# A change to a kernel

A Trainium2 kernel in raw Bass. Each change is traced through the code before it is run; then its result is given, and at the end why.

## The inputs

From the reference program:

~~~python
kernel_name = 'mk_adaln_d2_jaxref_r8_d8c63c'
~~~

The reference program's inputs, by name, type and shape:

~~~text
L0_attn_x: float32 [16, 256, 128]
L0_attn_Wattn: float32 [128, 384]
L0_attn_battn: float32 [384]
L0_attn_Wproj: float32 [128, 128]
L0_attn_bproj: float32 [128]
L0_attn_embk: float32 [128, 8]
L0_attn_embv: float32 [128, 8]
L0_ffn_gate_w: float32 [128, 8]
L0_ffn_c_fc: float32 [8, 128, 512]
L0_ffn_fc_bias: float32 [8, 1, 512]
L0_ffn_c_proj: float32 [8, 512, 128]
L0_ffn_proj_bias: float32 [8, 1, 128]
L0_c: float32 [16, 128]
L0_wmod: float32 [128, 768]
L1_attn_wq: float32 [128, 128]
L1_attn_bq: float32 [128]
L1_attn_wk: float32 [128, 128]
L1_attn_bk: float32 [128]
L1_attn_wv: float32 [128, 128]
L1_attn_bv: float32 [128]
L1_attn_wo: float32 [128, 128]
L1_attn_bo: float32 [128]
L1_attn_wi1: float32 [64, 128]
L1_attn_bi1: float32 [64]
L1_attn_wi2: float32 [1, 64]
L1_attn_bi2: float32 [1]
L1_ffn_Wr: float32 [128, 8]
L1_ffn_br: float32 [8]
L1_ffn_Wi: float32 [8, 128, 512]
L1_ffn_bi: float32 [8, 512]
L1_ffn_Wg: float32 [8, 128, 512]
L1_ffn_bg: float32 [8, 512]
L1_ffn_Wo: float32 [8, 512, 128]
L1_ffn_bo: float32 [8, 128]
L1_ffn_gamma: float32 [8, 128]
L1_ffn_beta: float32 [8, 128]
L1_c: float32 [16, 128]
L1_wmod: float32 [128, 768]
~~~

## The kernel

This version passes the check below. Parts that the changes do not touch are left out, as marked.

~~~python
from contextlib import ExitStack
import concourse.bass as bass
from concourse import mybir
ALU = mybir.AluOpType
ACT = mybir.ActivationFunctionType
AX = mybir.AxisListType
F32 = mybir.dt.float32
I32 = mybir.dt.int32
U32 = mybir.dt.uint32
BF16 = mybir.dt.bfloat16
P = 128
B, T, C, H = 16, 256, 128, 16
HD = C // H
NTOK = B * T
NT = NTOK // P
CH = 512
NCH = NTOK // CH
# ... lines 18 to 22 left out
TB = 8
TILES = T // TB
HALVES = 2 * B
E = 8
def view(ap, offset, dims):
    return bass.AP(ap.tensor, ap.offset + offset, [list(ap.ap[0])] + dims)
def wait(eng, sem, value):
    if isinstance(value, int) and value <= 0:
        return
    eng.wait_ge(sem, value)
def phase_semaphore(nc, k, name):
    sem = nc.alloc_semaphore(name)
    k.semaphores.append(sem)
    return sem
# ... lines 37 to 41 left out
class Chain:
    def __init__(self, eng, sem):
        self.eng, self.sem, self.n = eng, sem, 0
    def __call__(self, ins):
        self.n += 1
        ins.then_inc(self.sem, 1)
        self.eng.wait_ge(self.sem, self.n)
def norm_phase(nc, k, name, layer, which, beside, r=None):
    shift_i, scale_i = 3 * which, 3 * which + 1
    with ExitStack() as ctx:
        def sb(n, s, dt=F32):
            return ctx.enter_context(nc.sbuf_tensor(n + name, s, dt))
        def sem(n):
            return phase_semaphore(nc, k, n + name)
# ... lines 56 to 67 left out
        back, h_ready = sem("back"), sem("h_ready")
        block = ctx.enter_context(nc.Block())
# ... lines 70 to 174 left out
def spread(sp, a, b, paced=None):
# ... lines 176 to 192 left out
def open_phase(nc, d, k, a):
    with ExitStack() as ctx:
        def sb(n, s, dt=F32):
            return ctx.enter_context(nc.sbuf_tensor(n, s, dt))
        def sem(n):
            return phase_semaphore(nc, k, n)
# ... lines 199 to 218 left out
        x_in = [sem(f"x_in{i}") for i in range(NCH)]
        cond_in, w_in, emb_in, line_out, table_in = (sem(n) for n in ("cond_in", "w_in0", "emb_in", "line_out", "table_in"))
        wmod_in = [sem(f"wmod_in{l}") for l in range(2)]
        ident_ready, iota_ready = sem("ident_ready"), sem("iota_ready")
        pool_step, dve_step = sem("pool_step0"), sem("dve_step0")
# ... lines 224 to 226 left out
        rstd_ready, shift_ready, norm_done, back, h_ready = (sem(n) for n in ("rstd_ready0", "shift_ready0", "norm_done0", "back0", "h_ready0"))
# ... lines 228 to 232 left out
        block = ctx.enter_context(nc.Block())
        EARLY = 4
        @block.sync
        def _(sp):
# ... lines 237 to 266 left out
            for t in range(2 * TB):
                at = 2 * TB - 1 - t
# ... lines 269 to 281 left out
        def _(pool):
            step = Chain(pool, pool_step)
            step(pool.memset(k.ident[:, :], 0.0))
            pool.affine_select(out=k.ident[:, :], in_=k.ident[:, :], compare_op=ALU.not_equal, fill=1.0, base=0,
                               pattern=[[-1, P]], channel_multiplier=1).then_inc(ident_ready, 1)
# ... lines 287 to 290 left out
            pool.affine_select(out=flip[:, :], in_=flip[:, :], compare_op=ALU.not_equal, fill=1.0, base=1 - P,
                               pattern=[[1, P]], channel_multiplier=1).then_inc(flip_ready, 1)
# ... lines 293 to 295 left out
            def band(out, pattern, width):
                step(pool.affine_select(out=out, in_=out, compare_op=ALU.is_ge, fill=0.0, base=0,
                                        pattern=pattern, channel_multiplier=1))
                step(pool.affine_select(out=out, in_=out, compare_op=ALU.is_ge, fill=0.0, base=width - 1,
                                        pattern=[[-s, n] for s, n in pattern], channel_multiplier=-1))
# ... lines 301 to 308 left out
            for p in range(4):
                q = view(a.head_rows[QUADRANT * p:QUADRANT * (p + 1), 0, :], 0, [[HD, 4], [1, HD]])
                step(pool.affine_select(out=q, in_=q, compare_op=ALU.is_ge, fill=0.0, base=0,
                                        pattern=[[-TB, 4], [0, HD]], channel_multiplier=1))
                step(pool.affine_select(out=q, in_=q, compare_op=ALU.is_ge, fill=0.0, base=TB - 1,
                                        pattern=[[TB, 4], [0, HD]], channel_multiplier=-1))
            step(pool.memset(a.own_query[:, :, :], 0.0))
            for p in range(4):
                for h in range(4):
                    q = a.own_query[QUADRANT * p:QUADRANT * (p + 1), p, :]
                    step(pool.affine_select(out=q, in_=q, compare_op=ALU.not_equal, fill=1.0, base=-TB * h,
                                            pattern=[[-1, TB]], channel_multiplier=1))
            step(pool.memset(a.query_ones[:, :, :, :], 0.0))
            for p in range(4):
                q = a.query_ones[QUADRANT * p:QUADRANT * (p + 1), :, :, :]
                step(pool.affine_select(out=q, in_=q, compare_op=ALU.not_equal, fill=1.0, base=0,
                                        pattern=[[-TB, 4], [0, 4], [-1, TB]], channel_multiplier=1))
# ... lines 326 to 328 left out
            step(pool.affine_select(out=own, in_=own, compare_op=ALU.is_ge, fill=0.0, base=-3 * HD,
                                    pattern=[[-4 * HD, 4], [HD, 4]], channel_multiplier=1))
            step(pool.affine_select(out=own, in_=own, compare_op=ALU.is_ge, fill=0.0, base=4 * HD - 1,
                                    pattern=[[4 * HD, 4], [-HD, 4]], channel_multiplier=-1))
            step(pool.memset(a.fold[:, :, :], 0.0))
            m = view(a.fold[:, 0, :], 0, [[5 * HD, 4], [1, HD]])
            for r in range(P // HD):
                step(pool.affine_select(out=m, in_=m, compare_op=ALU.not_equal, fill=1.0, base=-HD * r,
                                        pattern=[[0, 4], [-1, HD]], channel_multiplier=1))
# ... lines 338 to 352 left out
        def _(pe):
            def rows_in(n):
# ... lines 355 to 545 left out
def rel_attention_phase(nc, k, a):
    with ExitStack() as ctx:
        def sb(n, s, dt=F32):
            return ctx.enter_context(nc.sbuf_tensor(n, s, dt))
        def sem(n):
            return phase_semaphore(nc, k, n)
# ... lines 552 to 568 left out
        inv_copied, y_ready, projd, gated, added = (sem(n) for n in ("inv_copied", "y_ready", "projd", "gated", "added"))
        summed, inv_ready, inv_spread, inv_turned = (sem(n) for n in ("summed", "inv_ready", "inv_spread", "inv_turned"))
        folded = sem("folded")
        block = ctx.enter_context(nc.Block())
        PAIRS = NP * B
        STEPS = PAIRS + NP + 1
        def exists(m):
            return 0 <= m < PAIRS
# ... lines 577 to 604 left out
        def _(sp):
            for b in range(2, B):
                if b % 2 == 0:
                    sp.wait_ge(a.q_out[b // 2], 16)
                sp.wait_ge(a.rel_ready, b - 1)
                spread(sp, a, b, score)
# ... lines 611 to 658 left out
        def _(pe):
            def scores(m):
# ... lines 661 to 674 left out
                for s in range(2):
                    for hp in range(2):
                        for i in range(4):
                            for z in range(2):
                                tile = 4 * (2 * j + s) + i
                                near = slice(max(0, TB * tile - NREL), TB * (tile + 1))
                                at = T + TB * z - TB * tile
# ... lines 682 to 782 left out
        def _(dve):
# ... lines 784 to 798 left out
            def normalize(b):
# ... lines 800 to 803 left out
                dve.tensor_tensor(y_T[:, b % 2, :], ps_y[:, 0, :], inv_y[:, :], ALU.mult).then_inc(y_ready, 1)
# ... lines 805 to 818 left out
        def _(act):
# ... lines 820 to 836 left out
            def gate(b):
                act.wait_ge(projd, b + 1)
                wait(act, added, b - 1)
                act.activation(upd[:, b % 2, :], ps_y[:, 0, :], ACT.Identity, scale=k.mod[:, 0, 2, b:b + 1],
                               bias=a.gate_bias[:, b:b + 1]).then_inc(gated, 1)
# ... lines 842 to 854 left out
KEPT = max(1, int(T * 0.3))
def sparse_loads(sp, d, a):
    def column(name, n):
        return d[name].rearrange("(p o) -> p o", o=1)[0:n, :]
    for i, name in enumerate(("wq", "wk", "wv", "wo")):
        sp.dma_start(a.w_rows[:, i, :], d["L1_attn_" + name]).then_inc(a.w_in, 16)
    sp.dma_start(a.wi1_rows[:, :], d["L1_attn_wi1"]).then_inc(a.w_in, 16)
    sp.dma_start(a.bq[:, :], column("L1_attn_bq", P), allow_slow_non_contiguous=True).then_inc(a.w_in, 16)
    sp.dma_start(a.bo[:, :], column("L1_attn_bo", P), allow_slow_non_contiguous=True).then_inc(a.w_in, 16)
    sp.dma_start(a.bi1[:, :], column("L1_attn_bi1", C // 2), allow_slow_non_contiguous=True).then_inc(a.w_in, 16)
    sp.dma_start(a.wi2[:, :], d["L1_attn_wi2"].rearrange("o p -> p o"), allow_slow_non_contiguous=True).then_inc(a.w_in, 16)
    sp.dma_start(a.bi2[:, :], bass.AP(d["L1_attn_bi2"].tensor, 0, [[0, P], [1, 1]]),
                 allow_slow_non_contiguous=True).then_inc(a.w_in, 16)
    for i, name in enumerate(("bk", "bv")):
        sp.dma_start(a.bkv[:, i * C:(i + 1) * C],
# ... lines 870 to 875 stand in the diff
            return ctx.enter_context(nc.sbuf_tensor(n, s, dt))
        def sem(n):
            return phase_semaphore(nc, k, n)
# ... lines 879 to 885 stand in the diff
        stats = sb("stats1", [P, NT, 6])
        moments = sb("moments1", [P, NT, 2])
        std, rstd, shift = sb("std1", [P, NT]), sb("rstd1", [P, NT]), sb("shift1", [P, NT])
        normed = sb("normed1", [P, 2, CH])
# ... lines 890 to 892 left out
        imp_col = sb("imp_col", [P, NT])
# ... lines 894 to 897 left out
        ps_q = ctx.enter_context(nc.psum_tensor("ps_q1", [P, CH], F32))
        ps_kv = ctx.enter_context(nc.psum_tensor("ps_kv1", [P, CH], F32))
        ps_i = ctx.enter_context(nc.psum_tensor("ps_i1", [P, CH], F32))
        ps_col = ctx.enter_context(nc.psum_tensor("ps_col1", [P, CH], F32))
# ... lines 902 to 909 stand in the diff
        block = ctx.enter_context(nc.Block())
# ... lines 911 to 935 stand in the diff
                pe.wait_ge(both_ready, 4 * (n + 1))
                wait(pe, added, n)
                for j in range(4):
                    m = pe.transpose(ps_c[:, j * P:(j + 1) * P], both[:, n % 2, j, :], k.ident[:, :])
# ... lines 940 to 947 left out
            def to_columns(n):
                pe.wait_ge(norm_done, n + 1)
                wait(pe, h_ready, n)
                for j in range(4):
                    m = pe.transpose(ps_out[:, j * P:(j + 1) * P], normed[:, n % 2, j * P:(j + 1) * P], k.ident[:, :])
                m.then_inc(back, 1)
            def hidden(n):
                pe.wait_ge(h_ready, n + 1)
# ... lines 956 to 978 left out
            pe.transpose(ps_kv[:, 0:C // 2], a.wi1_rows[:, :], k.ident[0:C // 2, 0:C // 2]).then_inc(w_turned, 1)
            for i in range(STEPS):
                if i == 3:
                    pe.wait_ge(w_copied, 3)
                    pe.wait_ge(wi2_ready, 1)
# ... lines 984 to 996 left out
                    combine(i)
                if chunk(i - 3):
                    keys_values(i - 3, 1)
# ... lines 1000 to 1006 stand in the diff
                    act.activation(part[:, n % 3, j, :], got[:, 0, t, :], ACT.Copy, scale=r.weight[:, t:t + 1]).then_inc(part_ready, 1)
            def deviation(n):
                act.wait_ge(var_ready, n + 1)
                act.activation(std[:, 4 * n:4 * n + 4], moments[:, 4 * n:4 * n + 4, 1], ACT.Sqrt,
                               bias=k.eps[:, 0:1]).then_inc(std_ready, 1)
            def normalize(n):
                act.wait_ge(shift_ready, n + 1)
                wait(act, back, n - 1)
# ... lines 1015 to 1019 left out
            def modulate(n):
                act.wait_ge(back, n + 1)
# ... lines 1022 to 1026 left out
                m.then_inc(h_ready, 1)
# ... lines 1028 to 1038 left out
            act.wait_ge(w_turned, 1)
            act.activation(w_T[:, :], ps_q[:, 0:3 * C], ACT.Copy).then_inc(w_copied, 1)
            act.activation(a.wo_T[:, :], ps_q[:, 3 * C:4 * C], ACT.Copy).then_inc(w_copied, 1)
            act.activation(wi1_T[:, :], ps_kv[:, 0:C // 2], ACT.Copy).then_inc(w_copied, 1)
# ... lines 1043 to 1059 left out
        def _(dve):
# ... lines 1061 to 1093 left out
                u = 2 * n + g
                dve.wait_ge(kv_ready, u + 1)
                dve.tensor_tensor(a.kv[:, 2 * u:2 * u + 2, :], ps_kv[:, :].rearrange("p (j c) -> p j c", j=2),
                                  view(a.bkv[:, :], 0, [[0, 2], [1, 2 * C]]), ALU.add).then_inc(kv_copied, 1)
# ... lines 1098 to 1104 stand in the diff
                dve.nop(nofuse=True)
                for j in range(4):
                    t = 4 * n + j
                    m = dve.scalar_tensor_tensor(out=compared[:, j, :], in0=imp_row[:, t // 2 * T:(t // 2 + 1) * T],
                                                 scalar=imp_col[:, t:t + 1], in1=before[:, t % 2, :],
                                                 op0=ALU.subtract, op1=ALU.is_gt, accum_out=a.rank[:, t:t + 1])
                m.then_inc(ranked, 1)
            dve.tensor_scalar(wi2_rep[:, :], k.ones[0:C // 2, :], a.wi2[:, 0:1], None, ALU.mult).then_inc(wi2_ready, 1)
            dve.tensor_scalar(a.gate_bias[:, :], k.mod[:, 1, 2, :], a.bo[:, 0:1], None, ALU.mult)
            dve.tensor_scalar(a.bq[:, :], a.bq[:, :], QK_SCALE, None, ALU.mult).then_inc(bq_ready, 1)
            dve.wait_ge(w_copied, 3)
# ... lines 1116 to 1135 left out
def flat_pieces():
    pieces = []
    for h in range(4):
        r = 0
        while r < KEPT:
            c, at = divmod(KEPT * h + r, P)
# ... lines 1142 to 1145 left out
def sparse_attention_phase(nc, k, a):
    with ExitStack() as ctx:
        def sb(n, s, dt=F32):
            return ctx.enter_context(nc.sbuf_tensor(n, s, dt))
        def sem(n):
            return phase_semaphore(nc, k, n)
# ... lines 1152 to 1169 left out
        y_done, inv_copied, y_ready, projd = (sem(n) for n in ("y_done1", "inv_copied1", "y_ready1", "projd1"))
        gated, added = sem("gated1"), sem("added1")
# ... lines 1172 to 1174 left out
        block = ctx.enter_context(nc.Block())
        k_at, v_at = 0, P
        ROUNDS = 2 * B
        def exists(m):
            return 0 <= m < ROUNDS
# ... lines 1180 to 1182 left out
        def _(sp):
            sp.wait_ge(values_clear, 1)
            for b in range(B):
                sp.wait_ge(v_ready, b + 1)
                wait(sp, gated, b - 2)
                for h, r, n, c, at in pieces:
                    sp.dma_start(view(v_flat[at:at + n, b % 3, c, :, :], HD * h, [[4 * HD, 4], [1, HD]]),
                                 view(v_rows[r:r + n, b % 2, :], HD * h, [[4 * HD, 4], [1, HD]])).then_inc(v_in[b % 2], 16)
# ... lines 1191 to 1363 left out
TOPK = 2
FF = 4 * C
FK = FF // P
CAPACITY = int(1.25 * NTOK * TOPK / E)
XS = 2 * P
MAXH = NTOK // P
SC = NTOK * TOPK // P + E - 1
PAIR_TILES = (SC - E) // 2
XTILES = PAIR_TILES + SC - 2 * PAIR_TILES
def halves(j):
    return 2 if j < PAIR_TILES else 1
def first_half(j):
    return 2 * min(j, PAIR_TILES) + max(j - PAIR_TILES, 0)
KT = TOPK * NT
def route_tables(nc, k, r, name, gate_w, gate_b, weights):
    r.w_in, r.const_ready, pool_step = (phase_semaphore(nc, k, n + name) for n in ("w_in", "const_ready", "pool_step"))
    r.rows_act, r.rows_dve, r.h_stored = (phase_semaphore(nc, k, n + name) for n in ("rows_act", "rows_dve", "h_stored"))
    r.tables_in, r.weights_in = phase_semaphore(nc, k, "tables_in" + name), phase_semaphore(nc, k, "weights_in" + name)
    r.loads = 16 if gate_b is None else 32
    def beside(block):
        @block.sync
        def _(sp):
            sp.dma_start(r.w[:, :], gate_w).then_inc(r.w_in, 16)
            if gate_b is not None:
                sp.dma_start(r.bias[:, :], bass.AP(gate_b.tensor, 0, [[0, P], [1, E]])).then_inc(r.w_in, 16)
            for f, (_, b) in enumerate(weights.fc):
                for g in range(FK):
                    sp.dma_start(r.fc_biases[:, :, f, g], b[:, g * P:(g + 1) * P].rearrange("e p -> p e"),
                                 allow_slow_non_contiguous=True).then_inc(r.tables_in, 16)
            for i, t in enumerate(weights.rows):
                sp.dma_start(r.out_rows[:, i, :, :], bass.AP(t.tensor, 0, [[0, P], [1, E * C]])).then_inc(r.tables_in, 16)
            for n in range(NCH):
                sp.wait_ge(r.rows_act, n + 1)
                sp.wait_ge(r.rows_dve, n + 1)
                sp.dma_start(k.h_dram.rearrange("(n p) c -> p n c", p=P)[:, 4 * n:4 * n + 4, :],
                             r.rows[:, 4 * n:4 * n + 4, 0:C]).then_inc(r.h_stored, 16)
        @block.gpsimd
        def _(pool):
            step = Chain(pool, pool_step)
            def count(out, pattern, base=0, channel_multiplier=0):
                step(pool.iota(out, pattern, base=base, channel_multiplier=channel_multiplier,
                               allow_small_or_imprecise_dtypes=True))
            step(pool.memset(r.later[:, :], 0.0))
            step(pool.affine_select(out=r.later[:, :], in_=r.later[:, :], compare_op=ALU.is_gt, fill=-1.0, base=0,
                                    pattern=[[1, P]], channel_multiplier=-1))
            count(r.prio[:, :], [[-1, E]], base=E)
            count(r.steps[:, :, :], [[0, E], [P, MAXH]])
            count(r.lane[:, :], [[1, P]])
            count(r.column[:, :], [[1, SC]])
            count(r.choice_id[:, :], [[P, KT]], base=1, channel_multiplier=1)
            count(r.slot_id[:, :], [[P, SC]], base=TOPK * NTOK + 1, channel_multiplier=1)
            count(r.tile_no[:, 0:PAIR_TILES, :], [[2, PAIR_TILES], [0, E]])
            count(r.tile_no[:, PAIR_TILES:XTILES, :], [[1, XTILES - PAIR_TILES], [0, E]], base=2 * PAIR_TILES)
            pool.sem_inc(r.const_ready, 1)
    return beside
GROUP = 8
def route_phase(nc, k, r, name, biased, capacity, weights):
    with ExitStack() as ctx:
        def sb(n, s, dt=F32):
            return ctx.enter_context(nc.sbuf_tensor(n + name, s, dt))
        def sem(n):
            return phase_semaphore(nc, k, n + name)
# ... lines 1426 to 1430 left out
        gap = sb("gap", [P, NT])
        upto = sb("upto", [P, KT, E])
        rank = sb("rank_e", [P, KT, E])
        ranked = sb("ranked_e", [P, KT, E])
        keep = sb("keep", [P, KT])
        need = sb("need", [P, E])
        pairs_i, odd_i = sb("pairs_i", [P, E], I32), sb("odd_i", [P, E], I32)
        pairs, odd = sb("pairs", [P, E]), sb("odd", [P, E])
        past, past_odd = sb("past", [P, E]), sb("past_odd", [P, E])
        bound, top_half = sb("bound", [P, E]), sb("top_half", [P, 1])
        start, last = sb("start", [P, E]), sb("last", [P, E])
        late = sb("late", [P, KT, E])
        past_all = sb("past_all", [P, XTILES])
# ... lines 1444 to 1450 stand in the diff
        column_hit = sb("column_hit", [P, 2 * GROUP, SC])
        owner_T = sb("owner_T", [SC, P])
        owner = sb("owner", [P, SC])
        token_f, second, free = sb("token_f", [P, SC]), sb("second", [P, SC]), sb("free", [P, SC])
# ... lines 1455 to 1462 left out
        block = ctx.enter_context(nc.Block())
        @block.sync
        def _(sp):
            if r.resident:
                for e in range(E):
                    for f, (w, _) in enumerate(weights.fc):
                        sp.dma_start(r.fc[:, e, f, :], w[e, :, :]).then_inc(r.weights_in, 16)
                    sp.dma_start(r.proj[:, e, :, :], weights.proj[e, :, :].rearrange("(f p) c -> p f c", p=P)).then_inc(r.weights_in, 16)
            sp.wait_ge(r.h_stored, 16 * NCH)
        @block.tensor
        def _(pe):
            pe.wait_ge(r.const_ready, 1)
            pe.wait_ge(hit_ready, 1)
            h = hit[:, :, :, :].rearrange("p c t e -> p (c t e)")
            pe.matmul(ps[:, 0, :], later[:, :], h, start=True, stop=False)
            pe.wait_ge(upto_ready, 1)
            pe.matmul(ps[:, 1, 0:E], k.ones[:, :], upto[:, KT - 1, :], start=True, stop=True).then_inc(total_ready, 1)
            pe.matmul(ps[:, 0, :], k.ones[:, :], upto[:, :, :].rearrange("p n e -> p (n e)"), start=False, stop=True).then_inc(rank_ready, 1)
            for n in range(KT):
                if n % GROUP == 0:
                    pe.wait_ge(lane_ready, n // GROUP + 1)
                pe.wait_ge(column_ready, n + 1)
                pe.matmul(ps[0:SC, 2, 0:P], column_hit[:, n % (2 * GROUP), :], lane_hit[:, n // GROUP % 2, n % GROUP, :],
                          start=n == 0, stop=n == KT - 1).then_inc(placed, 1)
            pe.wait_ge(owner_copied, 1)
            pe.transpose(ps[:, 0, 0:SC], owner_T[:, :], k.ident[0:SC, 0:SC]).then_inc(owner_turned, 1)
        @block.scalar
        def _(act):
            act.wait_ge(gap_ready, 1)
            act.activation(gap[:, :], gap[:, :], ACT.Exp).then_inc(exp_ready, 1)
            for n in range(KT):
                if n % GROUP == 0:
                    act.wait_ge(eq_ready, n // GROUP + 1)
                wait(act, placed, n - 2 * GROUP + 1)
                act.activation(column_hit[:, n % (2 * GROUP), :], column_eq[:, n // GROUP % 2, n % GROUP, :], ACT.Copy,
                               scale=choice_id[:, n:n + 1]).then_inc(column_ready, 1)
            act.wait_ge(placed, KT)
            act.activation(owner_T[:, :], ps[0:SC, 2, 0:P], ACT.Copy).then_inc(owner_copied, 1)
        @block.vector
        def _(dve):
# ... lines 1503 to 1507 left out
            dve.wait_ge(r.rows_act, NCH)
            dve.wait_ge(r.const_ready, 1)
            dve.wait_ge(r.w_in, r.loads)
# ... lines 1511 to 1564 left out
            for g in range(KT // GROUP):
                wait(dve, column_ready, GROUP * (g - 1))
                dve.tensor_tensor(column_eq[:, g % 2, :, :], view(column[:, :], 0, [[0, GROUP], [1, SC]]),
                                  view(part_f[:, 0, :], GROUP * g, [[1, GROUP], [0, SC]]), ALU.is_equal).then_inc(eq_ready, 1)
# ... lines 1569 to 1571 left out
            at = tile_no[:, :, :]
# ... lines 1573 to 1588 left out
            step(dve.tensor_scalar(r.token[:, :], token_f[:, :], 0.0, None, ALU.max))
            step(dve.scalar_tensor_tensor(out=free[:, :], in0=owner[:, :], scalar=0.0, in1=slot_id[:, :],
                                          op0=ALU.is_equal, op1=ALU.mult))
            step(dve.scalar_tensor_tensor(out=r.dest[:, :], in0=owner[:, :], scalar=-1.0, in1=free[:, :],
                                          op0=ALU.add, op1=ALU.add))
UNROLL = 4
ROWS = 8
LEAD = 2
def choice_rows(sp, k, r, n):
    for c in range(TOPK):
# ... lines 1599 to 1605 stand in the diff
    resident = r.resident
    with ExitStack() as ctx:
        def sb(n, s, dt=F32):
            return ctx.enter_context(nc.sbuf_tensor(n + name, s, dt))
        def sem(n):
            return phase_semaphore(nc, k, n + name)
        fc = sb("fc", [P, UNROLL, nf, FF])
        proj = sb("proj", [P, UNROLL, FK, C])
        fc_bias = sb("fc_bias", [P, UNROLL, nf * FK])
        fc_biases, out_rows, tables_in = r.fc_biases, r.out_rows, r.tables_in
        x_rows = sb("x_rows", [P, ROWS, 2, C])
# ... lines 1617 to 1632 left out
        halved, w_copied = sem("halved"), sem("w_copied")
        w_in = [sem(f"w_in{i}_") for i in range(UNROLL)]
        x_in = [sem(f"x_in{i}_") for i in range(ROWS)]
        x_turned, x_copied, fc_ready, act_ready = sem("x_turned"), sem("x_copied"), sem("fc_ready"), sem("act_ready")
        g_ready, out_ready, out_read, y_ready = sem("g_ready"), sem("out_ready"), sem("out_read"), sem("y_ready")
        stored = [sem(f"stored{i}_") for i in range(UNROLL)]
        block = ctx.enter_context(nc.Block())
        def exists(j):
            return 0 <= j < XTILES
        def count(j):
# ... lines 1643 to 1648 stand in the diff
                sp.wait_ge(halved, 1)
            else:
                sp.wait_ge(tables_in, 16 * (nf * FK + nr))
            for j in range(0 if resident else XTILES):
                s = j % UNROLL
                wait(sp, out_ready, j - UNROLL + 1)
                e = sp.value_load(r.expert[0:1, j:j + 1], min_val=0, max_val=E - 1)
                for f, (w, _) in enumerate(weights.fc):
                    sp.dma_start(fc[:, s, f, :], w[bass.ds(e, 1), :, :].rearrange("o p f -> (o p) f")).then_inc(w_in[s], 16)
                sp.dma_start(proj[:, s, :, :], weights.proj[bass.ds(e, 1), :, :].rearrange("o (f p) c -> p (o f) c", p=P)).then_inc(w_in[s], 16)
# ... lines 1659 to 1667 stand in the diff
            def first_layer(n):
                slot, w = n % UNROLL, P * halves(n)
                if resident:
                    pe.wait_ge(w_copied, n + 1)
                else:
                    pe.wait_ge(w_in[slot], 16 * nw * count(n))
                pe.wait_ge(x_copied, n + 1)
                for g in range(2):
                    for l in range(nf):
                        wait(pe, act_ready, 2 * nf * (n - 1) + g * nf + l + 1)
                        for f in (2 * g, 2 * g + 1):
                            m = pe.matmul(ps_h[:, l, g, f % 2, 0:w], fc[:, slot, l, f * P:(f + 1) * P], x_T[:, slot % 2, 0:w],
                                          start=True, stop=True)
                        m.then_inc(fc_ready, 1)
            def turn(n):
                slot = n % ROWS
                pe.wait_ge(x_in[slot], 16 * moved(n, ROWS))
# ... lines 1685 to 1688 left out
            def second_layer(j):
                s = j % UNROLL
                pe.wait_ge(g_ready if gated else act_ready, 2 * j + 2)
                wait(pe, out_read if gated else y_ready, j - 1)
# ... lines 1693 to 1705 left out
        def _(act):
            def copy_weights(n):
                s = n % UNROLL
                wait(act, out_ready, n - UNROLL + 1)
                wait(act, act_ready, 2 * nf * (n - UNROLL + 1))
# ... lines 1711 to 1713 left out
                act.activation(proj[:, s, :, :].rearrange("p f c -> p (f c)"), r.proj[:, bass.ds(e, 1), :, :].rearrange("p o f c -> p (o f c)"),
                               ACT.Copy).then_inc(w_copied, 1)
# ... lines 1716 to 1722 left out
            for n in range(-1, XTILES + 1):
                if exists(n):
                    if resident:
                        act.wait_ge(w_copied, n + 1)
                    slot, w = n % UNROLL, P * halves(n)
# ... lines 1728 to 1738 left out
                if exists(n):
                    act.wait_ge(x_turned, n + 1)
                    wait(act, fc_ready, 2 * nf * (n - 1))
                    act.activation(x_T[:, n % 2, 0:P * halves(n)], ps_x[:, 0:P * halves(n)], ACT.Copy).then_inc(x_copied, 1)
# ... lines 1743 to 1745 left out
        def _(dve):
            dve.wait_ge(tables_in, 16 * (nf * FK + nr))
            if gated:
                dve.tensor_scalar(fc_biases[:, :, 1, :], fc_biases[:, :, 1, :], 0.5, None, ALU.mult).then_inc(halved, 1)
            def gate(n, g):
                slot, w = n % 2, P * halves(n)
                dve.wait_ge(act_ready, 4 * n + 2 * g + 2)
                a1 = act1[:, slot, 2 * g:2 * g + 2, 0:w]
                dve.scalar_tensor_tensor(out=a1, in0=act2[:, slot, 2 * g:2 * g + 2, 0:w], scalar=1.0, in1=a1,
                                         op0=ALU.add, op1=ALU.mult).then_inc(g_ready, 1)
            def rows(j):
                e = dve.value_load(r.expert[0:1, bass.ds(j, 1)], min_val=0, max_val=E - 1)
                return [view(out_rows[:, i, bass.ds(e, 1), :], 0, [[1, C]]) for i in range(nr)]
# ... lines 1759 to 1765 stand in the diff
                out_b, = rows(j)
                dve.wait_ge(out_ready, j + 1)
                y_free(j)
                dve.tensor_tensor(y[:, s, 0:halves(j), :], ps_o[:, s % 2, 0:P * halves(j)].rearrange("p (h c) -> p h c", c=C),
                                  each(out_b, j), ALU.add).then_inc(y_ready, 1)
            def residual(j, out_b):
                s = j % UNROLL
                n = halves(j)
                c = cen[:, s % 2, 0:n, :]
                dve.wait_ge(out_ready, j + 1)
                dve.scalar_tensor_tensor(out=c, in0=ps_o[:, s % 2, 0:P * n].rearrange("p (h c) -> p h c", c=C), scalar=0.5,
                                         in1=x_rows[:, j % ROWS, 0:n, :], op0=ALU.mult, op1=ALU.add).then_inc(out_read, 1)
# ... lines 1778 to 1789 left out
            def normalize(j, gamma, beta):
# ... lines 1791 to 1801 left out
                m.then_inc(y_ready, 1)
# ... lines 1803 to 1818 left out
        def _(pool):
# ... lines 1820 to 1822 left out
            def gather(j):
                slot = j % ROWS
                for h in range(halves(j)):
                    c = first_half(j) + h
                    pool.indirect_dma_start(out=x_rows[:, slot, h, :], out_offset=None, in_=k.h_dram,
                                            in_offset=bass.IndirectOffsetOnAxis(ap=r.token[:, c:c + 1], axis=0)).then_inc(x_in[slot], 16)
            def scatter(j):
                slot = j % UNROLL
                pool.wait_ge(y_ready, j + 1)
                pool.nop(nofuse=True)
                for h in range(halves(j)):
                    c = first_half(j) + h
                    pool.indirect_dma_start(out=k.y_dram, out_offset=bass.IndirectOffsetOnAxis(ap=r.dest[:, c:c + 1], axis=0),
                                            in_=y[:, slot, h, :], in_offset=None).then_inc(stored[slot], 16)
# ... lines 1837 to 1844 stand in the diff
                if exists(j + ROWS):
# ... lines 1846 to 1857 stand in the diff
            return ctx.enter_context(nc.sbuf_tensor(n, s, dt))
        def sem(n):
            return phase_semaphore(nc, k, n)
        got, rows_in = r.got, r.rows_in
        part = sb("part_f", [P, 3, 4, C])
        both = sb("both_f", [P, 2, 4, C])
        rows = sb("rows_f", [P, NCH, CH])
# ... lines 1865 to 1867 left out
        turned, copied, stored = sem("turned_f"), sem("copied_f"), sem("stored_f")
        block = ctx.enter_context(nc.Block())
# ... lines 1870 to 1872 left out
        def _(pe):
            def combine(n):
                pe.wait_ge(both_ready, 4 * (n + 1))
                wait(pe, added, n - 1)
                for j in range(4):
                    m = pe.transpose(ps_c[:, n % 2, j * P:(j + 1) * P], both[:, n % 2, j, :], k.ident[:, :])
                m.then_inc(combined, 1)
            def to_rows(n):
                pe.wait_ge(added, n + 1)
                wait(pe, copied, n - 1)
                for j in range(4):
                    t = 4 * n + j
                    m = pe.transpose(ps_r[:, n % 2, j * P:(j + 1) * P], k.xT[:, t * P:(t + 1) * P], k.ident[:, :])
                m.then_inc(turned, 1)
            for i in range(NCH + 1):
                if chunk(i):
                    combine(i)
                if chunk(i - 1):
                    to_rows(i - 1)
        @block.scalar
        def _(act):
            def weigh(n):
                act.wait_ge(rows_in[n], 16 * TOPK)
                wait(act, both_ready, 4 * (n - 2))
                for j in range(4):
                    t = 4 * n + j
                    act.activation(part[:, n % 3, j, :], got[:, 0, t, :], ACT.Copy, scale=r.weight[:, t:t + 1]).then_inc(part_ready, 1)
            for i in range(NCH + 2):
                if chunk(i):
                    weigh(i)
                if chunk(i - 2):
                    act.wait_ge(turned, i - 1)
                    act.activation(rows[:, i - 2, :], ps_r[:, i % 2, :], ACT.Copy).then_inc(copied, 1)
        @block.vector
        def _(dve):
            def weigh(n):
                wait(dve, combined, n - 1)
                for j in range(4):
                    t = 4 * n + j
                    dve.wait_ge(part_ready, t + 1)
                    dve.scalar_tensor_tensor(out=both[:, n % 2, j, :], in0=got[:, 1, t, :], scalar=r.weight[:, NT + t:NT + t + 1],
                                             in1=part[:, n % 3, j, :], op0=ALU.mult, op1=ALU.add).then_inc(both_ready, 1)
            def add(n):
                dve.wait_ge(combined, n + 1)
                for s in range(2):
                    b = 2 * n + s
                    xs = k.xT[:, b * T:(b + 1) * T]
                    m = dve.scalar_tensor_tensor(out=xs, in0=ps_c[:, n % 2, s * T:(s + 1) * T], scalar=k.mod[:, 1, 5, b:b + 1],
                                                 in1=xs, op0=ALU.mult, op1=ALU.add)
                m.then_inc(added, 1)
            for i in range(NCH + 1):
                if chunk(i):
                    weigh(i)
                if chunk(i - 1):
                    add(i - 1)
        @block.sync
        def _(sp):
            for n in range(LEAD, NCH):
                choice_rows(sp, k, r, n)
            out = d["out"].rearrange("(n p) c -> p n c", p=P)
            for n in range(NCH):
# ... lines 1934 to 1946 stand in the diff
        r.fc_biases, r.out_rows = sb("fc_biases", [P, E, len(weights.fc), FK]), sb("out_rows", [P, len(weights.rows), E, C])
        with ExitStack() as early:
            def tb(n, s):
                return early.enter_context(nc.sbuf_tensor(n + name, s, F32))
            k.hT = tb("hT", [P, NTOK])
            r.w, r.bias, r.prio, r.later = tb("gate_w", [P, E]), tb("gate_b", [P, E]), tb("prio", [P, E]), tb("earlier", [P, P])
            r.steps, r.tile_no = tb("steps", [P, E, MAXH]), tb("tile_no", [P, XTILES, E])
            r.lane, r.column = tb("lane", [P, P]), tb("column", [P, SC])
            r.choice_id = tb("choice_id", [P, KT])
            r.slot_id = tb("slot_id", [P, SC])
            r.rows = tb("h_rows", [P, NT, C + E])
            norm_phase(nc, k, "_n" + name, layer, 1, route_tables(nc, k, r, name, gate_w, gate_b, weights), r)
# ... lines 1959 to 1972 stand in the diff
            return ctx.enter_context(nc.sbuf_tensor(n, s, dt))
        a = Place()
        a.qT, a.kv = sb("qT1", [P, NTOK]), sb("kv1", [P, NT, 2 * C])
        a.wo_T, a.bo, a.gate_bias = sb("wo_T", [P, C]), sb("bo1", [P, 1]), sb("gate_bias1", [P, B])
        a.rank, a.places = sb("rank", [P, NT]), sb("places", [P, KEPT])
        a.head_mask = sb("head_mask1", [P, 4])
        with ExitStack() as early:
            def tb(n, s):
                return early.enter_context(nc.sbuf_tensor(n, s, F32))
            a.w_rows = tb("w_rows1", [P, 4, C])
# ... lines 1983 to 1994 stand in the diff
    w = Place()
    w.fc = [(d["L1_ffn_Wi"], d["L1_ffn_bi"]), (d["L1_ffn_Wg"], d["L1_ffn_bg"])]
    w.proj = d["L1_ffn_Wo"]
# ... lines 1998 to 2004 stand in the diff
    with ExitStack() as ctx:
        def sb(n, s, dt=F32):
            return ctx.enter_context(nc.sbuf_tensor(n, s, dt))
# ... lines 2008 to 2013 left out
        k.y_dram = nc.dram_tensor("y_dram", (TOPK * NTOK + SC * P, C), F32, kind="Internal").ap()
# ... lines 2015 to 2017 left out
def layer0_attention(nc, d, k):
    with ExitStack() as ctx:
        def sb(n, s, dt=F32):
            return ctx.enter_context(nc.sbuf_tensor(n, s, dt))
# ... lines 2022 to 2027 left out
        a.head_mask, a.t_mask = sb("head_mask", [P, 4]), sb("t_mask", [P, TB])
# ... lines 2029 to 2036 left out
        a.spread_in = [phase_semaphore(nc, k, f"spread_in{i}") for i in range(2)]
        a.diag_ready, a.rel_ready = phase_semaphore(nc, k, "diag_ready"), phase_semaphore(nc, k, "rel_ready")
        with ExitStack() as early:
            def tb(n, s):
                return early.enter_context(nc.sbuf_tensor(n, s, F32))
# ... lines 2042 to 2067 left out
~~~

## The check

Each version is built for the chip and then run in the instruction-level simulator with its race detector on. The run must end, and the outputs must be finite and agree with the reference within bounds. A version can fail by a data race, a semaphore race, a deadlock, NaN or inf, wrong values, a read of memory that it has not written, or a refusal by the build. The simulator fills memory that was never written with NaN and refuses most reads of bytes that still belong to an earlier tile.

## Change 1, to the kernel above

~~~diff
--- before.py
+++ after.py
@@ -870,6 +870,21 @@
                      bass.AP(d["L1_attn_" + name].tensor, 0, [[0, P], [1, C]])).then_inc(a.w_in, 16)
     sp.wait_ge(a.w_in, 16 * 12)
 TINY = 2.0 ** -126
+def middle_constants(pool, a):
+    step = Chain(pool, a.pool_step)
+    before = a.before
+    step(pool.memset(before[:, :, :], -TINY))
+    step(pool.affine_select(out=before[:, :, :], in_=before[:, :, :], compare_op=ALU.is_gt, fill=0.0, base=0,
+                            pattern=[[P, 2], [-1, T]], channel_multiplier=1))
+    step(pool.memset(a.head_mask[:, :], 1.0))
+    for p in range(4):
+        m = a.head_mask[4 * HD * p:4 * HD * (p + 1), :]
+        step(pool.affine_select(out=m, in_=m, compare_op=ALU.is_ge, fill=0.0, base=0,
+                                pattern=[[-HD, 4]], channel_multiplier=1))
+        step(pool.affine_select(out=m, in_=m, compare_op=ALU.is_ge, fill=0.0, base=HD - 1,
+                                pattern=[[HD, 4]], channel_multiplier=-1))
+    pool.iota(a.places[:, :], [[1, KEPT]], base=0, channel_multiplier=0,
+              allow_small_or_imprecise_dtypes=True).then_inc(a.const_ready, 1)
 def middle_phase(nc, k, r, a):
     with ExitStack() as ctx:
         def sb(n, s, dt=F32):
@@ -879,7 +894,7 @@
         w_T = sb("w_T1", [P, 3 * C])
         wi1_T = sb("wi1_T", [P, C // 2])
         wi2_rep = sb("wi2_rep", [C // 2, P])
-        before = sb("before", [P, 2, T])
+        before = a.before
         got, rows_in = r.got, r.rows_in
         part = sb("part", [P, 3, 4, C])
         both = sb("both", [P, 2, 4, C])
@@ -902,8 +917,8 @@
         part_ready, both_ready, combined, added = sem("part_ready"), sem("both_ready"), sem("combined"), sem("added0")
         turned, stats_ready, var_ready, std_ready = sem("turned_m"), sem("stats_ready_m"), sem("var_ready_m"), sem("std_ready_m")
         rstd_ready, shift_ready, norm_done = sem("rstd_ready_m"), sem("shift_ready_m"), sem("norm_done_m")
-        back, h_ready, const_ready = sem("back_m"), sem("h_ready_m"), sem("const_ready_m")
-        w_turned, w_copied, wi2_ready, pool_step = sem("w_turned1"), sem("w_copied1"), sem("wi2_ready"), sem("pool_step_m")
+        back, h_ready = sem("back_m"), sem("h_ready_m")
+        w_turned, w_copied, wi2_ready = sem("w_turned1"), sem("w_copied1"), sem("wi2_ready")
         q_ready, kv_ready, hid_ready, imp_ready = sem("q_ready1"), sem("kv_ready1"), sem("hid_ready1"), sem("imp_ready1")
         q_copied, kv_copied, hid_copied, imp_copied = sem("q_copied1"), sem("kv_copied1"), sem("hid_copied1"), sem("imp_copied1")
         col_turned, col_ready, ranked, bq_ready = sem("col_turned"), sem("col_ready"), sem("ranked"), sem("bq_ready")
@@ -911,25 +926,10 @@
         STEPS = NCH + 5
         def chunk(n):
             return 0 <= n < NCH
-        @block.sync
-        def _(sp):
-            for n in range(LEAD, NCH):
-                choice_rows(sp, k, r, n)
         @block.gpsimd
         def _(pool):
-            step = Chain(pool, pool_step)
-            step(pool.memset(before[:, :, :], -TINY))
-            step(pool.affine_select(out=before[:, :, :], in_=before[:, :, :], compare_op=ALU.is_gt, fill=0.0, base=0,
-                                    pattern=[[P, 2], [-1, T]], channel_multiplier=1))
-            step(pool.memset(a.head_mask[:, :], 1.0))
-            for p in range(4):
-                m = a.head_mask[4 * HD * p:4 * HD * (p + 1), :]
-                step(pool.affine_select(out=m, in_=m, compare_op=ALU.is_ge, fill=0.0, base=0,
-                                        pattern=[[-HD, 4]], channel_multiplier=1))
-                step(pool.affine_select(out=m, in_=m, compare_op=ALU.is_ge, fill=0.0, base=HD - 1,
-                                        pattern=[[HD, 4]], channel_multiplier=-1))
-            pool.iota(a.places[:, :], [[1, KEPT]], base=0, channel_multiplier=0,
-                      allow_small_or_imprecise_dtypes=True).then_inc(const_ready, 1)
+            for n in range(LEAD, NCH):
+                slot_rows(pool, k, r, n)
         @block.tensor
         def _(pe):
             def combine(n):
@@ -1000,7 +1000,7 @@
         @block.scalar
         def _(act):
             def weigh(n):
-                act.wait_ge(rows_in[n], 16 * TOPK)
+                act.wait_ge(rows_in[n], 16 * TOPK * 4)
                 wait(act, both_ready, 4 * (n - 2))
                 for j in range(4):
                     t = 4 * n + j
@@ -1098,7 +1098,7 @@
             def rank(n):
                 dve.wait_ge(col_turned, n + 1)
                 if n == 0:
-                    dve.wait_ge(const_ready, 1)
+                    dve.wait_ge(a.const_ready, 1)
                 dve.tensor_copy(imp_col[:, 4 * n:4 * n + 4], ps_col[:, 0:4]).then_inc(col_ready, 1)
                 dve.wait_ge(col_ready, n + 1)
                 wait(dve, ranked, n)
@@ -1444,7 +1444,7 @@
         more = sb("more", [P, E, MAXH])
         slot = sb("slot_f", [P, KT])
         tile_e = sb("tile_e", [P, XTILES])
-        slot_i, part_i = sb("slot_i", [P, KT], I32), sb("part_i", [P, 2, KT], I32)
+        slot_i, part_i = r.slot, sb("part_i", [P, 2, KT], I32)
         part_f = sb("part_f", [P, 2, KT])
         lane_hit = sb("lane_hit", [P, 2, GROUP, P])
         column_eq = sb("column_eq", [P, 2, GROUP, SC])
@@ -1599,7 +1599,13 @@
         first = c * NT + 4 * n
         sp.dma_start(r.got[:, c, 4 * n:4 * n + 4, :],
                      k.y_dram.rearrange("(n p) c -> p n c", p=P)[:, first:first + 4, :]).then_inc(r.rows_in[n], 16)
-def expert_phase(nc, k, r, name, weights, gated, ahead):
+def slot_rows(pool, k, r, n):
+    for c in range(TOPK):
+        for t in range(4 * n, 4 * n + 4):
+            pool.indirect_dma_start(out=r.got[:, c, t, :], out_offset=None, in_=k.y_dram[0:SC * P, :],
+                                    in_offset=bass.IndirectOffsetOnAxis(ap=r.slot[:, c * NT + t:c * NT + t + 1], axis=0)
+                                    ).then_inc(r.rows_in[n], 16)
+def expert_phase(nc, k, r, name, weights, gated, ahead, constants):
     nf = len(weights.fc)
     nr = len(weights.rows)
     nw = nf + 2
@@ -1643,6 +1649,8 @@
             return j // UNROLL + 1
         def moved(j, ring=UNROLL):
             return sum(halves(i) for i in range(j % ring, j + 1, ring)) if j >= 0 else 0
+        def written(j):
+            return moved(j) if gated else count(j)
         @block.sync
         def _(sp):
             if gated:
@@ -1659,9 +1667,15 @@
                 sp.dma_start(fc_bias[:, s, :], fc_biases[:, bass.ds(e, 1), :, :]).then_inc(w_in[s], 16)
             if ahead:
                 ahead(sp)
+            if not gated:
+                for j in range(XTILES):
+                    at = P * first_half(j)
+                    sp.wait_ge(y_ready, j + 1)
+                    sp.dma_start(k.y_dram[at:at + P * halves(j), :].rearrange("(h p) c -> p h c", p=P),
+                                 y[:, j % UNROLL, 0:halves(j), :]).then_inc(stored[j % UNROLL], 16)
             for i in range(UNROLL):
-                sp.wait_ge(stored[i], 16 * moved(XTILES - 1 - (XTILES - 1 - i) % UNROLL))
-            for n in range(LEAD):
+                sp.wait_ge(stored[i], 16 * written(XTILES - 1 - (XTILES - 1 - i) % UNROLL))
+            for n in range(LEAD if gated else 0):
                 choice_rows(sp, k, r, n)
         @block.tensor
         def _(pe):
@@ -1759,7 +1773,7 @@
             def each(row, j):
                 return view(row, 0, [[0, halves(j)], [1, C]])
             def y_free(j):
-                wait(dve, stored[j % UNROLL], 16 * moved(j - UNROLL))
+                wait(dve, stored[j % UNROLL], 16 * written(j - UNROLL))
                 dve.nop(nofuse=True)
             def finish(j):
                 s = j % UNROLL
@@ -1837,8 +1851,6 @@
             for j in range(ROWS):
                 gather(j)
             for j in range(XTILES + 1):
-                if not gated and exists(j - 1):
-                    scatter(j - 1)
                 if gated and exists(j):
                     pool.wait_ge(var_ready, j + 1)
                     pool.tensor_tensor(inv_std[:, j % 2, 0:halves(j)], moments[:, j % 2, 0:halves(j), 1], exponent[:, 0:halves(j)], ALU.pow).then_inc(inv_ready, 1)
@@ -1846,12 +1858,23 @@
                     if gated:
                         pool.wait_ge(out_read, j + 1)
                         pool.nop(nofuse=True)
-                    elif j == 0:
+                    else:
                         pool.wait_ge(x_turned, j + 1)
                         pool.nop(nofuse=True)
                     gather(j + ROWS)
                 if gated and exists(j - 1):
                     scatter(j - 1)
+            if constants:
+                for i in range(ROWS):
+                    pool.wait_ge(x_in[i], 16 * moved(XTILES - 1 - (XTILES - 1 - i) % ROWS, ROWS))
+                pool.nop(nofuse=True)
+                constants(pool)
+            if not gated:
+                for i in range(UNROLL):
+                    pool.wait_ge(stored[i], 16 * written(XTILES - 1 - (XTILES - 1 - i) % UNROLL))
+                pool.nop(nofuse=True)
+                for n in range(LEAD):
+                    slot_rows(pool, k, r, n)
 def final_phase(nc, d, k, r):
     with ExitStack() as ctx:
         def sb(n, s, dt=F32):
@@ -1934,13 +1957,13 @@
                 sp.wait_ge(copied, n + 1)
                 sp.dma_start(out[:, 4 * n:4 * n + 4, :], rows[:, n, :].rearrange("p (j c) -> p j c", j=4)).then_inc(stored, 16)
             sp.wait_ge(stored, 16 * NCH)
-def experts(nc, d, k, name, layer, gate_w, gate_b, capacity, weights, gated, ahead, then):
+def experts(nc, d, k, name, layer, gate_w, gate_b, capacity, weights, gated, ahead, constants, then):
     with ExitStack() as ctx:
         def sb(n, s, dt=F32):
             return ctx.enter_context(nc.sbuf_tensor(n + name, s, dt))
         r = Place()
         r.weight, r.expert = sb("weight", [P, KT]), sb("expert", [P, XTILES], I32)
-        r.token, r.dest = sb("token", [P, SC], I32), sb("dest", [P, SC], I32)
+        r.token, r.dest, r.slot = sb("token", [P, SC], I32), sb("dest", [P, SC], I32), sb("slot_i", [P, KT], I32)
         r.resident = True
         if r.resident:
             r.fc, r.proj = sb("fc_all", [P, E, len(weights.fc), FF]), sb("proj_all", [P, E, FK, C])
@@ -1959,14 +1982,14 @@
             route_phase(nc, k, r, name, gate_b is not None, capacity, weights)
         r.got = sb("got", [P, TOPK, NT, C])
         r.rows_in = [phase_semaphore(nc, k, f"rows_in{n}_" + name) for n in range(NCH)]
-        expert_phase(nc, k, r, "_x" + name, weights, gated, ahead)
+        expert_phase(nc, k, r, "_x" + name, weights, gated, ahead, constants)
         then(r)
-def layer0_experts(nc, d, k, ahead, then):
+def layer0_experts(nc, d, k, ahead, constants, then):
     w = Place()
     w.fc = [(d["L0_ffn_c_fc"], d["L0_ffn_fc_bias"].rearrange("e o f -> (e o) f"))]
     w.proj = d["L0_ffn_c_proj"]
     w.rows = [d["L0_ffn_proj_bias"]]
-    experts(nc, d, k, "_m0", 0, d["L0_ffn_gate_w"], None, CAPACITY, w, False, ahead, then)
+    experts(nc, d, k, "_m0", 0, d["L0_ffn_gate_w"], None, CAPACITY, w, False, ahead, constants, then)
 def layers_between(nc, d, k):
     with ExitStack() as ctx:
         def sb(n, s, dt=F32):
@@ -1983,12 +2006,15 @@
             a.wi1_rows, a.wi2, a.bi2 = tb("wi1_rows", [C // 2, C]), tb("wi2", [C // 2, 1]), tb("bi2", [P, 1])
             a.bq, a.bi1, a.bkv = tb("bq1", [P, 1]), tb("bi1", [C // 2, 1]), tb("bkv1", [P, 2 * C])
             clear_semaphores(nc, k)
-            a.w_in = phase_semaphore(nc, k, "w_in1")
+            a.w_in, a.const_ready, a.pool_step = (phase_semaphore(nc, k, n) for n in ("w_in1", "const_ready_m", "pool_step_m"))
+            a.before = tb("before", [P, 2, T])
             def ahead(sp):
                 sparse_loads(sp, d, a)
             def then(r):
                 middle_phase(nc, k, r, a)
-            layer0_experts(nc, d, k, ahead, then)
+            def constants(pool):
+                middle_constants(pool, a)
+            layer0_experts(nc, d, k, ahead, constants, then)
             clear_semaphores(nc, k)
         sparse_attention_phase(nc, k, a)
 def layer1_experts(nc, d, k):
@@ -1998,7 +2024,7 @@
     w.rows = [d["L1_ffn_bo"], d["L1_ffn_gamma"], d["L1_ffn_beta"]]
     def then(r):
         final_phase(nc, d, k, r)
-    experts(nc, d, k, "_m1", 1, d["L1_ffn_Wr"], d["L1_ffn_br"], None, w, True, None, then)
+    experts(nc, d, k, "_m1", 1, d["L1_ffn_Wr"], d["L1_ffn_br"], None, w, True, None, None, then)
 class Place:
     pass
 def build(nc, d):
~~~

### Trace

1. Hunks in order.
 - `middle_constants` is new. It writes `a.before`, `a.head_mask` and `a.places`, and uses `a.pool_step` and `a.const_ready`.
 - `middle_phase` aliases `a.before`, drops two semaphores and its sync block, and has gpsimd issue `slot_rows` for n = 2..7.
 - The ACT wait becomes `16 * TOPK * 4`, and DVE waits on `a.const_ready`.
 - `route_phase` makes `slot_i` an alias of `r.slot`.
 - `slot_rows` gathers `r.got` from `y_dram[0:SC*P]`.
 - `expert_phase` adds `written`. For layer 0, SP stores linearly instead of a Pool scatter, and the Pool wait before each gather changes. The Pool tail runs the constants and the first `slot_rows`.
 - `experts`, `layer0_experts` and `layers_between` thread `constants` through and allocate `r.slot`, `a.before` and the semaphores.

2. Constants. NT = 32, KT = 64, SC = 64 + 7 = 71, PAIR_TILES = 31, XTILES = 31 + 9 = 40. The halves sum to 62 + 9 = 71, so linear stores cover rows 0 to 9087. That is exactly `[0:SC*P]`. `y_dram` has 8192 + 9088 rows, so nothing is out of bounds.

3. Row mapping. SP writes `y_dram[at:at + P*halves(j)]` with `"(h p) c -> p h c"`, at = 128·first_half(j). Lane p of column c therefore lands at row 128c + p. Tile 0 gives rows 0..255, tile 20 starts at 5120, tile 31 at 62·128 = 7936, and tile 39 at 70·128 = 8960, ending at 9088. Tile input uses `r.token[:, c:c+1]`, with the same column and lane. Does `slot_i` hold 128·column + lane? Columns match `part_f[:, 0, :]` against `iota [[1, SC]]`, base 0. Lanes have a base 0 iota too, and `slot_id` uses `[[P, SC]]` plus the partition. The lines that fill `slot_i` are left out, but `part_i` is a separate buffer for the two parts, so the printed names agree with an intact slot number.

4. Choices over capacity. Could such a choice lack a slot? SC = 64 + E − 1 columns are enough for all 8192 choices. The former scatter wrote only placed choices to their rows, while `choice_rows` read all 8192 rows. A separate `keep` tensor suggests that dropping acts on the weight. The deciding lines are left out. No printed line shows an invalid index.

5. Gather counts. `slot_rows(n)` issues 2·4 = 8 DMAs of 16 each on `rows_in[n]`, which is 128. ACT waits for 16·2·4 = 128, the full count. The Trainium skill's DMA page says only the full count proves that the data landed, and this is the full count. DVE reads `got[:, 1, t]` after `part_ready`, which follows that wait. The expert phase issues n = 0, 1 and the middle phase 2..7, so each chunk is filled once. Layer 1 keeps `choice_rows` on SP for n = 0, 1 (`LEAD if gated`), and `final_phase` has 2..7 with a wait of 32. Those match.

6. Store ring. `count(j) = j // 4 + 1`. For j = 0..3, `written(j-4)` is 0 and the wait is skipped. For j = 4, DVE waits `stored[0] >= 16`. For j = 20 it waits for 16·5 = 80, and for j = 39 `stored[3] >= 16*9`. Each SP store adds 16. Can stores j and j+4 be in flight together on one semaphore? Store j+4 needs `y_ready >= j+5`, which needs `y_free(j+4)`, which needs store j complete. They are serialised. SP reads `y` only after `y_ready >= j+1`, attached to the writing `tensor_tensor`.

7. SP progress. SP passes `tables_in`, skips the resident loop and runs `ahead(sp)`, whose wait of 192 covers its own loads only. It then stores. DVE may stall at j = 4 until SP arrives, but the loads need nothing from DVE. No cycle forms.

8. Final waits. For i = 0 the last tile is 39 − 39%4 = 36, so the wait is 16·10. For i = 3 it is tile 39, also 160. Forty stores over four semaphores give ten each. Pool repeats these waits before `slot_rows`, so the y_dram reads are ordered after every write from another queue.

9. Removed Pool scatter. Its `y_ready` wait previously held back the later gathers. Now `gather(j + ROWS)` follows `pool.wait_ge(x_turned, j + 1)` for every j. At j = 0 it refills slot 0 after turn 0, at j = 15 slot 7 (tile 23), and at j = 31 slot 7 with tile 39. ACT's `x_turned, n + 1` confirms one increment per tile. In layer 0, `x_rows` is read by the turn, and the DVE reader `residual` belongs to the gated path. PE saw the old x_in count full before turning, so two fillings cannot mix.

10. Pool tail. For i = 0 the last tile is 32 and moved = 2·4 + 1 = 9 DMAs, so 144. For i = 7 it is tile 39: tiles 7, 15, 23 give 6 and tiles 31, 39 give 2, so 8 DMAs and 128. Both totals are reached by issued gathers.

11. Constants. The Pool chain waits after every memset and select, which covers the hazard between Q7 cores that the Trainium skill's GPSIMD page warns of. The iota increments `const_ready` after the chain has completed `before`. DVE waits on it at `rank(0)`. Is the semaphore cleared in between? `experts` runs `expert_phase` and then `then(r)` with no clear; the clears stand before the allocation and after `layer0_experts`. `rows_in` crosses the same boundary. `head_mask` sits in the outer stack and `before` in `early`, both alive.

12. Names and space. `before` and the two `_m` semaphores are no longer allocated in the middle phase, and `slot_i` is removed from the route phase. `const_ready_m` differs from `const_ready_m0`. `before` adds 2 KiB to the norm, route and expert phases, and `r.slot` 256 B. The total cannot be formed from the printed lines, and the growth is small. Argument orders match in both `experts` calls, and layer 1 passes None for `constants`.

13. Operand legality. The indirect source is a DRAM view at row 0, the index a `[P,1]` int32 column, the output a `[P,C]` row block: the form of the existing `gather`. SWDGE issue from gpsimd is the right engine. DVE wrote `r.slot` in the preceding route block.

14. Weighing. No fault follows from the printed lines. The riskiest new access is the indirect read of `y_dram` through `r.slot`. Its order is closed by the Pool waits on `stored[i]` at 160, and its extent by 71·128 rows all written. The remaining doubt is the unseen content of `slot_i` and the space total. The forecast is a pass.

Verdict before the run: it passes the check (chance of passing: 85 in 100).

### Result

The version passed the check.

## Why change 1 passed

A near version failed with a data race:

~~~text
RaceCondition: Serialization hazard (Pool instruction with Q7 core 2 reading SBUF partitions 32-47 then Pool instruction with Q7 core 0 reading SBUF partitions 32-47): the earlier instruction completes at semaphore $150 >= 144 and engine Pool has only waited for $150 >= 128 when the current instruction issues; two Q7 cores both reading, or both writing, the same 16 SBUF partitions at the same time can corrupt data and hang the Pool engine (seen on trn2 hardware). Make the Pool engine wait for the earlier instruction's completion before it issues the current one.
Earlier instruction:
[cut]
~~~

From that version to this one:

~~~diff
--- before.py
+++ after.py
@@ -1603,5 +1603,5 @@
     for c in range(TOPK):
         for t in range(4 * n, 4 * n + 4):
-            pool.indirect_dma_start(out=r.got[:, c, t, :], out_offset=None, in_=k.y_dram,
+            pool.indirect_dma_start(out=r.got[:, c, t, :], out_offset=None, in_=k.y_dram[0:SC * P, :],
                                     in_offset=bass.IndirectOffsetOnAxis(ap=r.slot[:, c * NT + t:c * NT + t + 1], axis=0)
                                     ).then_inc(r.rows_in[n], 16)
@@ -1866,4 +1866,7 @@
                     scatter(j - 1)
             if constants:
+                for i in range(ROWS):
+                    pool.wait_ge(x_in[i], 16 * moved(XTILES - 1 - (XTILES - 1 - i) % ROWS, ROWS))
+                pool.nop(nofuse=True)
                 constants(pool)
             if not gated:
~~~

The riskiest place is the moment when `constants(pool)` starts after the gather loop. In that loop Pool waits for `x_turned, j + 1`, last at j = 31, so the gathers of tiles 32 to 39 may be unfinished. Each reads its index column from `r.token` on 128 partitions. The `head_mask` selects start at partition `4 * HD * p`, which is 32 for p = 1. Cores are counted from the operand's start partition, so Q7 core 0 reads partitions 32-47 there, while core 2 may still read them for a gather.

The near version lacked the loop of waits on `x_in[i]`. Its message names core 2, then core 0, on partitions 32-47, with completion at 144 and only 128 waited for. The likely pair is a gather of one of tiles 32 to 38 and the select at p = 1. Slots 0 to 6 end at 9 DMAs, 144, and tiles 24 to 30 bring them to 128. Slot 7 ends at 8 DMAs, 128.

The rule comes from the message: two Q7 cores may not read the same 16 partitions at once. The added `pool.wait_ge(x_in[i], ...)` demands each final total before the first constant. In the kernel before the change the constants stood in `middle_phase`, after `expert_phase`, whose tiles all consume their gathers.

On a chip. No chip run of this version is shown, and a pass in the simulator leaves that open.

The trace in hindsight. Step 10 decided it: it recounted the final totals, 144 for slot 0 and 128 for slot 7, and both hold. It checked only that the waits can be met, and did not say what they protect. Step 11 looked at hazards inside the chain, not at a select starting on partition 32 beside an unfinished gather. Steps 3 and 4 rested on left-out lines that fill `slot_i`, step 9 partly on the left-out body of the turn, and step 12 on an unformed space total. The pass settles these for the simulator: the build found space, and the slot numbers gave right values on the check's inputs.

To carry over. When Pool compute instructions with an operand that starts at a partition other than 0, and so maps the Q7 cores differently, are moved behind indirect DMAs on the same queue, check that Pool has first passed, for every such DMA, a wait for its full count or for a signal that another engine gave after such a wait (as `x_turned` here for tiles 0 to 31), or a plain drain of Pool.
